# Projected features kept in PSUM and read there by the vector engine, with single-buffered transpose and projection banks and a new wait scheme

A Trainium2 kernel in raw Bass, reviewed for correctness before it was run.

## The reference

~~~python
import numpy as np
import jax
import jax.numpy as jnp
def _softmax(x, axis=-1):
    return jax.nn.softmax(x, axis=axis)
def _gelu(x):
    return jax.nn.gelu(x, approximate=True)
def _silu(x):
    return jax.nn.silu(x)
def _sigmoid(x):
    return jax.nn.sigmoid(x)
def _layernorm(x, axis=-1, eps=1e-05):
    m = jnp.mean(x, axis=axis, keepdims=True)
    v = jnp.var(x, axis=axis, keepdims=True)
    return (x - m) / jnp.sqrt(v + eps)
def _scatter_add(tgt, idx, src, axis=0):
    return tgt.at[idx].add(src)
def _segment_sum(src, seg, n):
    return jax.ops.segment_sum(src, seg, n)
kernel_name = 'mk_rec_standalone_d1_rec_r8_e301df'
def setup_inputs(seed: int=0):
    np.random.seed(seed)
    _w = jnp.asarray
    def _rec_inputs():
        import jax
        import jax.numpy as jnp
        _rk = jax.random.key(seed)
        r_x = -0.000392918 + 0.999932 * jax.random.normal(jax.random.fold_in(_rk, 1), (2048, 32, 64), jnp.float32)
        return r_x
    r_x = _rec_inputs()
    def _L0_rec_setup():
        import jax, jax.numpy as jnp
        import numpy as np
        B, F, E = (1024, 32, 64)
        key = jax.random.key(seed)
        k1, k2 = jax.random.split(key)
        x = jax.random.normal(k1, (B, F, E), dtype=jnp.float32)
        W = jax.random.normal(k2, (E, E), dtype=jnp.float32) * (1.0 / np.sqrt(E))
        return {'x': x, 'W': W}
    _L0_rec_all = _L0_rec_setup()
    _L0_rec_in = {k: v for k, v in _L0_rec_all.items() if k in ('W',)}
    del _L0_rec_all
    return {'r_x': r_x, 'L0_rec_W': _L0_rec_in['W']}
def reference(r_x, L0_rec_W):
    import jax
    import jax.numpy as jnp
    def _L0_rec_ref(x, W):
        import jax, jax.numpy as jnp
        import numpy as np
        B, F, E = (1024, 32, 64)
        f = x.shape[1]
        i_idx, j_idx = jnp.triu_indices(f, k=1)
        xw = jnp.einsum('bfe,ed->bfd', x, W)
        return xw[:, i_idx, :] * x[:, j_idx, :]
    y = _L0_rec_ref(r_x, L0_rec_W)
    return y
_drawn_inputs = setup_inputs
def setup_inputs(seed=0):
    import zlib
    import numpy as np
    out = dict(_drawn_inputs(seed))
    spreads = {}
    factors = {}
    for name, (base, spread) in spreads.items():
        noise = np.random.default_rng([zlib.crc32(name.encode()), seed]).standard_normal(out[name].shape)
        drawn = base * np.exp(spread * noise) if base else spread * noise
        out[name] = jnp.asarray(drawn.astype(out[name].dtype))
    for name, factor in factors.items():
        out[name] = (out[name] * factor).astype(out[name].dtype)
    return out
~~~

## The kernel before

This version passed the check below.

~~~python
from contextlib import ExitStack
import concourse.bass as bass
from concourse import mybir
ALU = mybir.AluOpType
F32 = mybir.dt.float32
LANES = 128
ROWS = 4
XBUFS = 2
GROUP = 8
FIRST = 4
CUTS = (0, 165, 330, 496)
CHUNKS = len(CUTS) - 1
ALIGN = 256
def pair_pieces(F):
    chunks = [[] for _ in range(CHUNKS)]
    at = 0
    for i in range(F - 1):
        j = i + 1
        while j < F:
            c = next(c for c in range(CHUNKS) if at < CUTS[c + 1])
            n = min(F - j, CUTS[c + 1] - at)
            chunks[c].append((i, j, n, at - CUTS[c]))
            at += n
            j += n
    return chunks
def pairwise_interaction_kernel(nc: bass.Bass, x: bass.AP, W: bass.AP, out: bass.AP):
    B, F, E = x.shape
    PAIRS = F * (F - 1) // 2
    TILES = B // LANES
    LOADS = TILES // ROWS
    GROUPS = F // GROUP
    PAIRED = GROUP // 2
    SLOT = max(CUTS[c + 1] - CUTS[c] for c in range(CHUNKS))
    chunks = pair_pieces(F)
    assert B % (LANES * ROWS) == 0 and CUTS[-1] == PAIRS
    assert 2 * E == LANES and F % GROUP == 0 and GROUP == 2 * FIRST and PAIRED * LANES == 512
    x_loads = x.rearrange("(g p r) f e -> g p r f e", p=LANES, r=ROWS)
    out_tiles = out.rearrange("(g p r) q e -> g r p (q e)", p=LANES, r=ROWS)
    with ExitStack() as ctx:
        def sb(name, shape):
            return ctx.enter_context(nc.sbuf_tensor(name, shape, F32))
        def psum(name, shape):
            return ctx.enter_context(nc.psum_tensor(name, shape, F32))
        def sem(name):
            return ctx.enter_context(nc.semaphore(name))
        skew = -(-nc.sbuf_base // 32) * 32 % ALIGN
        if skew:
            sb("skew", [LANES, (ALIGN - skew) // 4])
        x_sb = [sb(f"x_sb{n}", [LANES, ROWS, F, E]) for n in range(XBUFS)]
        xw_first = [sb(f"xw_first{n}", [LANES, GROUP, E]) for n in range(2)]
        xw_rest = sb("xw_rest", [LANES, F - GROUP, E])
        out_ring = [sb(f"out_ring{n}", [LANES, SLOT * E]) for n in range(CHUNKS)]
        W_sb = sb("W_sb", [LANES, E])
        identity = sb("identity", [LANES, LANES])
        xT_sb = [sb(f"xT_sb{n}", [LANES, PAIRED, LANES]) for n in range(2)]
        xwT_sb = [sb(f"xwT_sb{n}", [LANES, PAIRED, LANES]) for n in range(2)]
        xT_ps = [psum(f"xT_ps{n}", [LANES, PAIRED, LANES]) for n in range(2)]
        xwT_ps = [[psum(f"xwT_ps{n}_{odd}", [LANES, PAIRED, LANES]) for odd in range(2)] for n in range(2)]
        xw_ps = [psum(f"xw_ps{n}", [LANES, GROUP, E]) for n in range(2)]
        W_landed = [sem(f"W_landed{odd}") for odd in range(2)]
        identity_zeroed = sem("identity_zeroed")
        identity_ready = sem("identity_ready")
        x_landed = [[sem(f"x_landed{n}_{r}") for r in range(ROWS if n == 0 else 1)] for n in range(LOADS)]
        transposed = sem("transposed")
        xT_copied = sem("xT_copied")
        first_projected = sem("first_projected")
        projected = [sem(f"projected{odd}") for odd in range(2)]
        xwT_copied = sem("xwT_copied")
        turned_back = sem("turned_back")
        xw_copied = sem("xw_copied")
        chunk_ready = sem("chunk_ready")
        stored = [sem(f"stored{n}") for n in range(CHUNKS)]
        block = ctx.enter_context(nc.Block())
        @block.gpsimd
        def _(pool):
            nc.gpsimd.memset(identity[:], 0.0).then_inc(identity_zeroed, 1)
            pool.wait_ge(identity_zeroed, 1)
            nc.gpsimd.affine_select(out=identity[:], in_=identity[:], compare_op=ALU.not_equal, fill=1.0,
                                    base=0, pattern=[[-1, LANES]], channel_multiplier=1).then_inc(identity_ready, 1)
        @block.sync
        def _(sp):
            for r in range(ROWS):
                sp.dma_start(x_sb[0][:, r], x_loads[0, :, r]).then_inc(x_landed[0][r], 16)
                if r == 0:
                    sp.dma_start(W_sb[E:, :], W).then_inc(W_landed[1], 16)
            for g in range(1, XBUFS):
                sp.dma_start(x_sb[g][:], x_loads[g]).then_inc(x_landed[g][0], 16)
            for t in range(TILES):
                g, r = divmod(t, ROWS)
                for c in range(CHUNKS):
                    sp.wait_ge(chunk_ready, t * CHUNKS + c + 1)
                    q0, q1 = CUTS[c], CUTS[c + 1]
                    sp.dma_start(out_tiles[g, r, :, q0 * E:q1 * E],
                                 out_ring[c][:, 0:(q1 - q0) * E]).then_inc(stored[c], 16)
            for slot in range(CHUNKS):
                sp.wait_ge(stored[slot], 16 * TILES)
        groups = [(t, g) for t in range(TILES) for g in range(GROUPS)][1:]
        def xw_of(t, g):
            return xw_first[t % 2][:] if g == 0 else xw_rest[:, (g - 1) * GROUP:g * GROUP, :]
        @block.tensor
        def _(pe):
            def transpose_pairs(t, f, n, to):
                load, r = divmod(t, ROWS)
                buf = load % XBUFS
                if f == 0 and r < len(x_landed[load]):
                    pe.wait_ge(x_landed[load][r], 16)
                for m in range(n):
                    two = x_sb[buf][:, r, f + 2 * m:f + 2 * m + 2, :].rearrange("p f e -> p (f e)")
                    last = nc.tensor.transpose(to[:, m, :], two, identity[:])
                last.then_inc(transposed, 1)
            def project_first(half):
                pe.wait_ge(xT_copied, half + 1)
                for m in range(FIRST // 2):
                    for odd in range(2):
                        rows = slice(odd * E, (odd + 1) * E)
                        last = nc.tensor.matmul(xwT_ps[half][odd][:, m, 0:E], xT_sb[half][rows, m, :],
                                                W_sb[rows, :], start=True, stop=True)
                last.then_inc(first_projected, 1)
            def transpose_group(s):
                t, g = groups[s]
                pe.wait_ge(xT_copied, s + 1)
                transpose_pairs(t, g * GROUP, PAIRED, xT_ps[s % 2])
            def project_group(s):
                pe.wait_ge(xT_copied, s + 3)
                if s < 2:
                    pe.wait_ge(xw_copied, s + 1)
                else:
                    pe.wait_ge(xwT_copied, s - 1)
                for odd in range(2):
                    rows = slice(odd * E, (odd + 1) * E)
                    nc.tensor.matmul(xwT_ps[s % 2][odd][rows, :, :], W_sb[rows, :], xT_sb[s % 2][rows, :, :],
                                     start=True, stop=True).then_inc(projected[odd], 1)
            def turn_back_group(s):
                pe.wait_ge(xwT_copied, s + 1)
                if s >= 2:
                    pe.wait_ge(xw_copied, s + 1)
                for m in range(PAIRED):
                    two = xw_ps[s % 2][:, 2 * m:2 * m + 2, :].rearrange("p f e -> p (f e)")
                    last = nc.tensor.transpose(two, xwT_sb[s % 2][:, m, :], identity[:])
                last.then_inc(turned_back, 1)
            pe.wait_ge(identity_ready, 1)
            for half in range(2):
                transpose_pairs(0, half * FIRST, FIRST // 2, xT_ps[half])
            for odd in range(2):
                pe.wait_ge(W_landed[odd], 16)
            for half in range(2):
                project_first(half)
            transpose_group(0)
            for s in range(len(groups)):
                if s + 1 < len(groups):
                    transpose_group(s + 1)
                project_group(s)
                if s > 0:
                    turn_back_group(s - 1)
            turn_back_group(len(groups) - 1)
        @block.scalar
        def _(act):
            def copy_first(half):
                act.wait_ge(first_projected, half + 1)
                for odd in range(2):
                    last = nc.scalar.copy(xw_first[0][:, half * FIRST + odd:(half + 1) * FIRST:2, :],
                                          xwT_ps[half][odd][:, 0:FIRST // 2, 0:E])
                last.then_inc(xw_copied, 1)
            def copy_xT(s):
                act.wait_ge(transposed, s + 3)
                nc.scalar.copy(xT_sb[s % 2][:], xT_ps[s % 2][:]).then_inc(xT_copied, 1)
            def copy_xwT(s):
                for odd in range(2):
                    rows = slice(odd * E, (odd + 1) * E)
                    act.wait_ge(projected[odd], s + 1)
                    last = nc.scalar.copy(xwT_sb[s % 2][rows, :, :], xwT_ps[s % 2][odd][rows, :, :])
                last.then_inc(xwT_copied, 1)
            def copy_xw(s):
                t, g = groups[s]
                if g == 1 and t > 0:
                    act.wait_ge(chunk_ready, t * CHUNKS)
                    done, r = divmod(t - 1, ROWS)
                    if r == ROWS - 1 and done + XBUFS < LOADS:
                        act.dma_start(x_sb[done % XBUFS][:], x_loads[done + XBUFS]).then_inc(
                            x_landed[done + XBUFS][0], 16)
                act.wait_ge(turned_back, s + 1)
                nc.scalar.copy(xw_of(t, g), xw_ps[s % 2][:]).then_inc(xw_copied, 1)
            act.dma_start(W_sb[0:E, :], W).then_inc(W_landed[0], 16)
            for half in range(2):
                act.wait_ge(transposed, half + 1)
                nc.scalar.copy(xT_sb[half][:, 0:FIRST // 2, :], xT_ps[half][:, 0:FIRST // 2, :]).then_inc(xT_copied, 1)
            for half in range(2):
                copy_first(half)
            copy_xT(0)
            for s in range(len(groups)):
                if s + 1 < len(groups):
                    copy_xT(s + 1)
                copy_xwT(s)
                if s > 0:
                    copy_xw(s - 1)
            copy_xw(len(groups) - 1)
        @block.vector
        def _(dve):
            for t in range(TILES):
                load, r = divmod(t, ROWS)
                buf = load % XBUFS
                for c in range(CHUNKS):
                    if t > 0:
                        dve.wait_ge(stored[c], 16 * t)
                    slot = out_ring[c][:].rearrange("p (q e) -> p q e", e=E)
                    for i, j, n, place in chunks[c]:
                        if i == 0 and r < len(x_landed[load]):
                            dve.wait_ge(x_landed[load][r], 16)
                        if j == i + 1 and t == 0 and i in (0, FIRST):
                            dve.wait_ge(xw_copied, i // FIRST + 1)
                        elif j == i + 1 and i % GROUP == 0:
                            dve.wait_ge(xw_copied, t * GROUPS + i // GROUP + 2)
                        one = xw_of(t, i // GROUP)[:, i % GROUP:i % GROUP + 1, :]
                        last = nc.vector.tensor_tensor(
                            slot[:, place:place + n, :], one.to_broadcast([LANES, n, E]),
                            x_sb[buf][:, r, j:j + n, :], ALU.mult)
                    last.then_inc(chunk_ready, 1)
def kernel(r_x, L0_rec_W):
    import numpy as _np
    import concourse.bacc as _bacc
    from concourse import mybir as _mybir
    from concourse.bass_utils import run_bass_kernel_spmd as _run
    nc = _bacc.Bacc("TRN2", target_bir_lowering=False, num_devices=1)
    arrays, args = {}, []
    for name, a in (("x", r_x), ("W", L0_rec_W)):
        a = _np.ascontiguousarray(a)
        arrays[f"in_{name}_dram"] = a
        args.append(nc.dram_tensor(f"in_{name}_dram", a.shape, _mybir.dt.from_np(a.dtype), kind="ExternalInput").ap())
    batch, features, width = arrays["in_x_dram"].shape
    out = nc.dram_tensor("out_dram", (batch, features * (features - 1) // 2, width), _mybir.dt.float32,
                         kind="ExternalOutput").ap()
    pairwise_interaction_kernel(nc, *args, out)
    r = _run(nc, [arrays], core_ids=[0])
    return r.results[0]["out_dram"]
~~~

## The change

The change removes the ScalarE copy that moved every finished group of projected features from PSUM to SBUF. The last transpose now leaves its result in a PSUM bank owned by that group, and VectorE multiplies straight from there. To fit eight banks, the transpose and projection staging buffers drop to one copy each, with waits added for their reuse. The reload of x moves to its own step on the ScalarE queue.

~~~diff
--- before.py
+++ after.py
@@ -46,18 +46,17 @@
         skew = -(-nc.sbuf_base // 32) * 32 % ALIGN
         if skew:
             sb("skew", [LANES, (ALIGN - skew) // 4])
         x_sb = [sb(f"x_sb{n}", [LANES, ROWS, F, E]) for n in range(XBUFS)]
-        xw_first = [sb(f"xw_first{n}", [LANES, GROUP, E]) for n in range(2)]
-        xw_rest = sb("xw_rest", [LANES, F - GROUP, E])
         out_ring = [sb(f"out_ring{n}", [LANES, SLOT * E]) for n in range(CHUNKS)]
         W_sb = sb("W_sb", [LANES, E])
         identity = sb("identity", [LANES, LANES])
         xT_sb = [sb(f"xT_sb{n}", [LANES, PAIRED, LANES]) for n in range(2)]
         xwT_sb = [sb(f"xwT_sb{n}", [LANES, PAIRED, LANES]) for n in range(2)]
-        xT_ps = [psum(f"xT_ps{n}", [LANES, PAIRED, LANES]) for n in range(2)]
-        xwT_ps = [[psum(f"xwT_ps{n}_{odd}", [LANES, PAIRED, LANES]) for odd in range(2)] for n in range(2)]
-        xw_ps = [psum(f"xw_ps{n}", [LANES, GROUP, E]) for n in range(2)]
+        xT_ps = psum("xT_ps", [LANES, PAIRED, LANES])
+        xwT_ps = [psum(f"xwT_ps{odd}", [LANES, PAIRED, LANES]) for odd in range(2)]
+        xw_first = [psum(f"xw_first{n}", [LANES, GROUP, E]) for n in range(2)]
+        xw_rest = [psum(f"xw_rest{n}", [LANES, GROUP, E]) for n in range(1, GROUPS)]
         W_landed = [sem(f"W_landed{odd}") for odd in range(2)]
         identity_zeroed = sem("identity_zeroed")
         identity_ready = sem("identity_ready")
         x_landed = [[sem(f"x_landed{n}_{r}") for r in range(ROWS if n == 0 else 1)] for n in range(LOADS)]
@@ -65,10 +64,10 @@
         xT_copied = sem("xT_copied")
         first_projected = sem("first_projected")
         projected = [sem(f"projected{odd}") for odd in range(2)]
         xwT_copied = sem("xwT_copied")
+        first_copied = sem("first_copied")
         turned_back = sem("turned_back")
-        xw_copied = sem("xw_copied")
         chunk_ready = sem("chunk_ready")
         stored = [sem(f"stored{n}") for n in range(CHUNKS)]
         block = ctx.enter_context(nc.Block())
         @block.gpsimd
@@ -95,53 +94,58 @@
             for slot in range(CHUNKS):
                 sp.wait_ge(stored[slot], 16 * TILES)
         groups = [(t, g) for t in range(TILES) for g in range(GROUPS)][1:]
         def xw_of(t, g):
-            return xw_first[t % 2][:] if g == 0 else xw_rest[:, (g - 1) * GROUP:g * GROUP, :]
+            return xw_first[t % 2] if g == 0 else xw_rest[g - 1]
         @block.tensor
         def _(pe):
-            def transpose_pairs(t, f, n, to):
+            def transpose_pairs(t, f, n):
                 load, r = divmod(t, ROWS)
                 buf = load % XBUFS
                 if f == 0 and r < len(x_landed[load]):
                     pe.wait_ge(x_landed[load][r], 16)
                 for m in range(n):
                     two = x_sb[buf][:, r, f + 2 * m:f + 2 * m + 2, :].rearrange("p f e -> p (f e)")
-                    last = nc.tensor.transpose(to[:, m, :], two, identity[:])
+                    last = nc.tensor.transpose(xT_ps[:, m, :], two, identity[:])
                 last.then_inc(transposed, 1)
             def project_first(half):
                 pe.wait_ge(xT_copied, half + 1)
+                if half > 0:
+                    pe.wait_ge(first_copied, half)
                 for m in range(FIRST // 2):
                     for odd in range(2):
                         rows = slice(odd * E, (odd + 1) * E)
-                        last = nc.tensor.matmul(xwT_ps[half][odd][:, m, 0:E], xT_sb[half][rows, m, :],
-                                                W_sb[rows, :], start=True, stop=True)
+                        last = nc.tensor.matmul(xwT_ps[odd][:, m, 0:E], xT_sb[half][rows, m, :], W_sb[rows, :],
+                                                start=True, stop=True)
                 last.then_inc(first_projected, 1)
             def transpose_group(s):
                 t, g = groups[s]
-                pe.wait_ge(xT_copied, s + 1)
-                transpose_pairs(t, g * GROUP, PAIRED, xT_ps[s % 2])
+                pe.wait_ge(xT_copied, s + 2)
+                transpose_pairs(t, g * GROUP, PAIRED)
             def project_group(s):
                 pe.wait_ge(xT_copied, s + 3)
-                if s < 2:
-                    pe.wait_ge(xw_copied, s + 1)
+                if s == 0:
+                    pe.wait_ge(first_copied, 2)
                 else:
-                    pe.wait_ge(xwT_copied, s - 1)
+                    pe.wait_ge(xwT_copied, s)
                 for odd in range(2):
                     rows = slice(odd * E, (odd + 1) * E)
-                    nc.tensor.matmul(xwT_ps[s % 2][odd][rows, :, :], W_sb[rows, :], xT_sb[s % 2][rows, :, :],
+                    nc.tensor.matmul(xwT_ps[odd][rows, :, :], W_sb[rows, :], xT_sb[s % 2][rows, :, :],
                                      start=True, stop=True).then_inc(projected[odd], 1)
             def turn_back_group(s):
+                t, g = groups[s]
                 pe.wait_ge(xwT_copied, s + 1)
-                if s >= 2:
-                    pe.wait_ge(xw_copied, s + 1)
+                if g == 1 and t > 0:
+                    pe.wait_ge(chunk_ready, t * CHUNKS)
                 for m in range(PAIRED):
-                    two = xw_ps[s % 2][:, 2 * m:2 * m + 2, :].rearrange("p f e -> p (f e)")
+                    two = xw_of(t, g)[:, 2 * m:2 * m + 2, :].rearrange("p f e -> p (f e)")
                     last = nc.tensor.transpose(two, xwT_sb[s % 2][:, m, :], identity[:])
                 last.then_inc(turned_back, 1)
             pe.wait_ge(identity_ready, 1)
             for half in range(2):
-                transpose_pairs(0, half * FIRST, FIRST // 2, xT_ps[half])
+                if half > 0:
+                    pe.wait_ge(xT_copied, half)
+                transpose_pairs(0, half * FIRST, FIRST // 2)
             for odd in range(2):
                 pe.wait_ge(W_landed[odd], 16)
             for half in range(2):
                 project_first(half)
@@ -158,43 +162,43 @@
             def copy_first(half):
                 act.wait_ge(first_projected, half + 1)
                 for odd in range(2):
                     last = nc.scalar.copy(xw_first[0][:, half * FIRST + odd:(half + 1) * FIRST:2, :],
-                                          xwT_ps[half][odd][:, 0:FIRST // 2, 0:E])
-                last.then_inc(xw_copied, 1)
+                                          xwT_ps[odd][:, 0:FIRST // 2, 0:E])
+                last.then_inc(first_copied, 1)
             def copy_xT(s):
                 act.wait_ge(transposed, s + 3)
-                nc.scalar.copy(xT_sb[s % 2][:], xT_ps[s % 2][:]).then_inc(xT_copied, 1)
+                if s >= 2:
+                    for odd in range(2):
+                        act.wait_ge(projected[odd], s - 1)
+                else:
+                    act.wait_ge(first_projected, s + 1)
+                nc.scalar.copy(xT_sb[s % 2][:], xT_ps[:]).then_inc(xT_copied, 1)
             def copy_xwT(s):
+                if s >= 2:
+                    act.wait_ge(turned_back, s - 1)
                 for odd in range(2):
                     rows = slice(odd * E, (odd + 1) * E)
                     act.wait_ge(projected[odd], s + 1)
-                    last = nc.scalar.copy(xwT_sb[s % 2][rows, :, :], xwT_ps[s % 2][odd][rows, :, :])
+                    last = nc.scalar.copy(xwT_sb[s % 2][rows, :, :], xwT_ps[odd][rows, :, :])
                 last.then_inc(xwT_copied, 1)
-            def copy_xw(s):
-                t, g = groups[s]
-                if g == 1 and t > 0:
-                    act.wait_ge(chunk_ready, t * CHUNKS)
-                    done, r = divmod(t - 1, ROWS)
-                    if r == ROWS - 1 and done + XBUFS < LOADS:
-                        act.dma_start(x_sb[done % XBUFS][:], x_loads[done + XBUFS]).then_inc(
-                            x_landed[done + XBUFS][0], 16)
-                act.wait_ge(turned_back, s + 1)
-                nc.scalar.copy(xw_of(t, g), xw_ps[s % 2][:]).then_inc(xw_copied, 1)
+            def reload(load):
+                act.wait_ge(chunk_ready, (load - XBUFS + 1) * ROWS * CHUNKS)
+                act.dma_start(x_sb[load % XBUFS][:], x_loads[load]).then_inc(x_landed[load][0], 16)
             act.dma_start(W_sb[0:E, :], W).then_inc(W_landed[0], 16)
             for half in range(2):
                 act.wait_ge(transposed, half + 1)
-                nc.scalar.copy(xT_sb[half][:, 0:FIRST // 2, :], xT_ps[half][:, 0:FIRST // 2, :]).then_inc(xT_copied, 1)
+                nc.scalar.copy(xT_sb[half][:, 0:FIRST // 2, :], xT_ps[:, 0:FIRST // 2, :]).then_inc(xT_copied, 1)
             for half in range(2):
                 copy_first(half)
             copy_xT(0)
             for s in range(len(groups)):
                 if s + 1 < len(groups):
                     copy_xT(s + 1)
                 copy_xwT(s)
-                if s > 0:
-                    copy_xw(s - 1)
-            copy_xw(len(groups) - 1)
+                t, g = groups[s]
+                if g == 3 and t > 0 and t % ROWS == 0 and t // ROWS + XBUFS - 1 < LOADS:
+                    reload(t // ROWS + XBUFS - 1)
         @block.vector
         def _(dve):
             for t in range(TILES):
                 load, r = divmod(t, ROWS)
@@ -206,11 +210,11 @@
                     for i, j, n, place in chunks[c]:
                         if i == 0 and r < len(x_landed[load]):
                             dve.wait_ge(x_landed[load][r], 16)
                         if j == i + 1 and t == 0 and i in (0, FIRST):
-                            dve.wait_ge(xw_copied, i // FIRST + 1)
+                            dve.wait_ge(first_copied, i // FIRST + 1)
                         elif j == i + 1 and i % GROUP == 0:
-                            dve.wait_ge(xw_copied, t * GROUPS + i // GROUP + 2)
+                            dve.wait_ge(turned_back, t * GROUPS + i // GROUP)
                         one = xw_of(t, i // GROUP)[:, i % GROUP:i % GROUP + 1, :]
                         last = nc.vector.tensor_tensor(
                             slot[:, place:place + n, :], one.to_broadcast([LANES, n, E]),
                             x_sb[buf][:, r, j:j + n, :], ALU.mult)
~~~

## The check

The check is the build for the chip, then a run in the instruction-level simulator with its race detector on. The run must end, and the outputs must be finite and agree with the reference within bounds. The ways it can end:

A. it passes
B. a data race: two accesses to the same memory (SBUF, PSUM or DRAM) that nothing orders, a PSUM bank conflict among them
C. a semaphore race: a wait that different increments can meet, or an increment or clear that is not ordered with a wait and can change what the wait sees
D. deadlock or hang: instructions wait on each other for ever, whether the build finds the cycle, the simulator stops, or the run times out
E. NaN or inf turns up in an output or on the way
F. wrong values: finite, but they differ from the reference by more than the check allows
G. a read of memory that was never written or still holds another tile's data, or an access out of bounds
H. the build refuses the kernel: no space, an operand or instruction that the hardware rules do not allow, or a check of the builder such as low-precision accumulation
I. the chip stops the program with an error

## The review, before the run

**Space.** Each PSUM tensor is 512 fp32 per partition, exactly one 2 KiB bank. `xT_ps` takes 1, `xwT_ps` 2, `xw_first` 2 and `xw_rest` 3, which makes 8 of 8. SBUF use shrinks.

**Counts, with s = 4t+g-1.** `transposed` and `xT_copied` reach s+3 after group s. `projected[odd]`, `xwT_copied` and `turned_back` reach s+1.

- `xT_ps`: `pe.wait_ge(xT_copied, s + 2)` is the copy of group s-1. The second half of the prologue waits for `xT_copied` 1. Safe.
- `xT_sb[s % 2]`: the copy waits for `projected[odd]` at s-1, which is `project_group(s-2)`. For s = 0 and 1 it waits for `first_projected` s+1. Safe.
- `xwT_ps`: `project_group(s)` waits for `xwT_copied` s, the copy of s-1. Group 0 waits for `first_copied` 2, and `project_first(1)` waits for `first_copied` 1. Safe.
- `xwT_sb[s % 2]`: `act.wait_ge(turned_back, s - 1)` covers `turn_back_group(s-2)`. Safe.
- `xw_rest`: `turn_back_group` for g = 1 waits for `chunk_ready` at 3t, so tile t-1 is consumed. Groups 2 and 3 follow in PE order. Safe.
- `xw_first[t % 2]`, written by PE for t >= 1: the g = 1 wait of tile t-1 already proved that tile t-2 was finished. Safe.
- VectorE's `dve.wait_ge(turned_back, t * GROUPS + i // GROUP)` equals s+1 for (t, g). Safe.
- `x_sb`: `reload(2)` waits for `chunk_ready` 12 and `reload(3)` for 24, which end tiles 3 and 7. PE reads of those tiles precede their `turned_back`, on which VectorE waited. Safe.

**Deadlock.** ACT's `copy_xwT(s)` needs `turn_back_group(s-2)`, which PE issues in iteration s-1. PE's wait on `chunk_ready` needs only the groups of the previous tile. At s = 18, `copy_xwT(18)` has already required `turned_back` 17, whose g = 1 wait saw `chunk_ready` 12, so the reload cannot block. No cycle found.

**Semaphores.** Each compute semaphore has one incrementing engine, and each load of x has its own semaphore or set of semaphores. Stores to one ring slot are chained through `stored[c]` and `chunk_ready`.

**Rules and numerics.** VectorE takes one PSUM and one SBUF input. ScalarE's new write to PSUM is fp32. The arithmetic is unchanged.

**The place that deserves the least trust is `xw_first[0]` in tile 0.** It used to be SBUF and is now one PSUM bank. `copy_first(0)` writes features 0–3 and raises `first_copied` to 1. VectorE then passes `dve.wait_ge(first_copied, i // FIRST + 1)` with i = 0 and reads that bank for i = 0..3. Those reads are 31, 30, 29 and 28 pairs of 64 elements; the first alone is 1984 elements, about 2 µs at one per cycle.

The same increment releases `project_first(1)` on PE, which is only four small matmuls. ACT then runs `copy_first(1)`, writing `xw_first[0][:, half * FIRST + odd:(half + 1) * FIRST:2, :]`, features 4–7, on all 128 partitions. ACT waits only for `first_projected` 2, and nothing makes it wait for VectorE.

The bytes are disjoint, but the bank and all four quadrants are the same. The Trainium skill's PSUM page says a ScalarE write and a VectorE read in one bank × quadrant collide even at disjoint columns, and must be guarded by bank. The old half-by-half handoff was sound in SBUF. Here the two accesses are unordered and very likely overlap in time.

Making VectorE wait for `first_copied` 2 before i = 0, or giving the halves different banks, would order them. The remaining doubt is whether the detector judges ScalarE against VectorE by bank or only by bytes.

Chances: A 18%, B 75%, C 1%, D 1%, E 0.5%, F 1.5%, G 1%, H 1.5%, I 0.5%.

Forecast: B

## The result

The version failed with a data race.

~~~text
PsumBankConflict: PSUM bank conflict (core 0): Activation WRITE(xw_first0) and the earlier DVE READ(xw_first0) both use PSUM bank 3, partitions 0-31, and nothing orders them: the earlier instruction is DVE instruction #4 and engine Activation is only synchronized with DVE instructions through #0. Two engines may not access one 2048-byte PSUM bank within the same 32-partition quadrant at the same time, reads included and whether or not their bytes overlap (here partitions 0-127 on DVE and 0-127 on Activation): the bank is one single-ported RAM per partition and the hardware does not arbitrate. On trn2 the NEFF runs to completion and NRT reports TRAINIUM_NC_ERROR_TYPE_PSUM_COLLISION (NRT_EXEC_COMPLETED_WITH_ERR, code 1004), a colliding read can return corrupted data and a colliding Activation or DVE write is mostly dropped; measured for every pairing of a PE write, an Activation read or write and a DVE read or write in one block, clean across quadrants and across banks. Order the two with a semaphore wait, or put them on different banks. (neuron-cc's scheduler fences such pairs, in a pass concourse does not run; Tile serializes the accesses to each PSUM bank.)
Prior Instruction I-1676 : DVE TensorTensor out=[dt.float32@out_ring0_set+5760:[[10624, 128], [1, 1792]]] in=[dt.float32@xw_first0_set+192:[[512, 128], [0, 28], [1, 64]], dt.float32@x_sb0_set+256:[[8192, 128], [1, 1792]]] op=AluOpType.mult 
Current Instruction I-1100 : ACT TensorCopy wait:S[first_projected]>=2 out=[dt.float32@xw_first0_set+256:[[512, 128], [128, 2], [1, 64]]] in=[dt.float32@xwT_ps0_set:[[512, 128], [128, 2], [1, 64]]] 
~~~

## The repair

A later version passed the same check. Against the failing version:

~~~diff
--- before.py
+++ after.py
@@ -96,6 +96,9 @@
         groups = [(t, g) for t in range(TILES) for g in range(GROUPS)][1:]
         def xw_of(t, g):
             return xw_first[t % 2] if g == 0 else xw_rest[g - 1]
+        def xw_row(t, i):
+            bank = xw_first[1] if t == 0 and FIRST <= i < GROUP else xw_of(t, i // GROUP)
+            return bank[:, i % GROUP:i % GROUP + 1, :]
         @block.tensor
         def _(pe):
             def transpose_pairs(t, f, n):
@@ -136,6 +139,8 @@
                 pe.wait_ge(xwT_copied, s + 1)
                 if g == 1 and t > 0:
                     pe.wait_ge(chunk_ready, t * CHUNKS)
+                elif g == 0 and t == 1:
+                    pe.wait_ge(chunk_ready, 2)
                 for m in range(PAIRED):
                     two = xw_of(t, g)[:, 2 * m:2 * m + 2, :].rearrange("p f e -> p (f e)")
                     last = nc.tensor.transpose(two, xwT_sb[s % 2][:, m, :], identity[:])
@@ -162,7 +167,7 @@
             def copy_first(half):
                 act.wait_ge(first_projected, half + 1)
                 for odd in range(2):
-                    last = nc.scalar.copy(xw_first[0][:, half * FIRST + odd:(half + 1) * FIRST:2, :],
+                    last = nc.scalar.copy(xw_first[half][:, half * FIRST + odd:(half + 1) * FIRST:2, :],
                                           xwT_ps[odd][:, 0:FIRST // 2, 0:E])
                 last.then_inc(first_copied, 1)
             def copy_xT(s):
@@ -214,7 +219,7 @@
                             dve.wait_ge(first_copied, i // FIRST + 1)
                         elif j == i + 1 and i % GROUP == 0:
                             dve.wait_ge(turned_back, t * GROUPS + i // GROUP)
-                        one = xw_of(t, i // GROUP)[:, i % GROUP:i % GROUP + 1, :]
+                        one = xw_row(t, i)
                         last = nc.vector.tensor_tensor(
                             slot[:, place:place + n, :], one.to_broadcast([LANES, n, E]),
                             x_sb[buf][:, r, j:j + n, :], ALU.mult)
~~~

## Which parts matter

Each of these was run through the same check:

- only the part of the repair at lines 99 to 99 (from `@block.tensor`) of the failing version: failed with a data race, as before
- only the part of the repair at lines 139 to 139 (from `for m in range(PAIRED):`) of the failing version: failed with a data race, as before
- only the part of the repair at lines 165 to 165 (from `last = nc.scalar.copy(xw_first[0][:, half * FIRST + odd:(half + 1) * F`) of the failing version: read memory that it had not written, or went out of bounds ("RuntimeError: Attempt to read data for psum tensor xw_first0 (id: 4) accessed memory that's uninitialized")
- the repair without its part at lines 139 to 139 (from `for m in range(PAIRED):`) of the failing version: failed with a data race ("PsumBankConflict: PSUM bank conflict (core 0): PE WRITE(xw_first1) and the earlier DVE READ(xw_first1) both use PSUM bank 4, partitions 0-31, and nothing orders them: the earlier instruction is DVE instruction #9 and engine PE is only synchronized with DVE instructions through #0. Two engines may not access one 2048-byte PSUM bank within the same 32-partition quadrant at the same time, reads included and whether or not their bytes overlap (here partitions 0-127 on DVE and 0-127 on PE): the bank is one single-ported RAM per partition and the hardware does")
- the repair without its part at lines 165 to 165 (from `last = nc.scalar.copy(xw_first[0][:, half * FIRST + odd:(half + 1) * F`) of the failing version: failed with a data race, as before
- the repair without its part at lines 217 to 217 (from `one = xw_of(t, i // GROUP)[:, i % GROUP:i % GROUP + 1, :]`) of the failing version: read memory that it had not written, or went out of bounds ("RuntimeError: Attempt to read data for psum tensor xw_first0 (id: 4) accessed memory that's uninitialized")

## Why

**The fault.** In the passing version `xw_first[0]` was an SBUF tensor, and tile 0 handed it over in two halves. The change declares it as `psum(f"xw_first{n}", [LANES, GROUP, E])`, which is 8 × 64 fp32 = 2048 bytes per partition, one whole bank. The half-by-half handoff stayed. Its halves have disjoint bytes, but they now share a bank on all 128 partitions.

**Order of events in tile 0.**

- `copy_first(0)` writes features 0–3 and raises `first_copied` to 1.
- That lets VectorE pass `dve.wait_ge(first_copied, i // FIRST + 1)` at i = 0 and read the bank for i = 0 to 3.
- It also lets PE pass `pe.wait_ge(first_copied, half)` and run `project_first(1)`, which raises `first_projected` to 2.
- ScalarE then starts `copy_first(1)`, which writes features 4–7 into the same bank after waiting only for `first_projected`.

**The message, decoded.** The VectorE read is at `xw_first0_set+192`. 192 = 3 × 64, so it is feature 3, with 28 pairs. Its output offset 5760 = 90 × 64, and 31 + 30 + 29 = 90, so it is the fourth VectorE instruction of tile 0. The ScalarE write is at offset 256 = 4 × 64 and waits for `first_projected` 2. It is the `odd` = 0 copy of `copy_first(1)`.

"Only synchronized with DVE instructions through #0" follows from the waits. Before this copy ScalarE waits only on PE, and PE has waited on nothing that VectorE increments.

No existing VectorE semaphore could help. The first `chunk_ready` comes after chunk 0, whose pairs 118–144 belong to i = 4, and those need `first_copied` 2. A ScalarE wait on it here would deadlock (not run).

**The repair.** `copy_first` now writes `xw_first[half]`, so the second half goes to another bank. This removes the shared bank, and without this line the race stays. It is a cure: the two accesses may still overlap in time, but on different banks.

The other parts make that move valid.

- `xw_row` and `one = xw_row(t, i)` send tile 0's reads of features 4–7 to `xw_first[1]`. Without the call, VectorE reads features of `xw_first0` that nothing has written, as two runs show. The helper alone changes nothing.
- `pe.wait_ge(chunk_ready, 2)` guards the new use of `xw_first[1]`, which PE overwrites for tile 1, group 0. Without it PE's write conflicts with DVE instruction #9. Counting tile 0's pieces, chunk 0 has six and chunk 1 begins with the rest of i = 5, then i = 6 and i = 7. So #9 is i = 7, the last read of that bank in tile 0, and it lies in chunk 1, so `chunk_ready` 2 covers it. Alone, this wait does not touch the original race.

A smaller alternative is to make VectorE wait for `first_copied` 2 at i = 0, giving up the early start (not run). The runs do not show how long the accesses overlap on hardware.

## On a chip

Yes, it can do harm if the accesses overlap in time. The Trainium skill's page "PSUM — Partial Sum Buffer" reports that a ScalarE write and a VectorE read of one bank and quadrant raise `PSUM_COLLISION` (status 1004) even at disjoint columns, and that colliding reads mostly return wrong data. No chip run of this kernel is shown.

## The review in hindsight

The review was right. The step that decided it was to notice that `xw_first[0]` had become one PSUM bank while tile 0 still filled it in two halves, and that `copy_first(1)` waits "only for `first_projected` 2". The accesses it named include both instructions that the tool later reported, and its remaining doubt, whether the detector judges by bank or by bytes, was settled in favour of the bank.

The second of its two suggested fixes was too short. It says that "giving the halves different banks, would order them". Different banks do not order the accesses; they make order unnecessary. The move also needs two things that the review does not mention: tile 0's reads must be redirected, and PE must wait before it overwrites `xw_first[1]`.

The review's own argument for that bank, "the g = 1 wait of tile t-1 already proved that tile t-2 was finished", is empty at t = 1, because the g = 1 wait applies only for t > 0. That was harmless while tile 0 left `xw_first[1]` alone.

## What to carry to other kernels

When a buffer moves from SBUF to PSUM, check every handoff of part of it again: accesses by two engines to disjoint bytes still conflict if they share a bank and a 32-partition quadrant and nothing orders them. For each early-release semaphore, ask whether the producer's next write goes to the bank that the released consumer is still reading. When data moves to another bank to avoid this, redirect its readers and recheck who next overwrites that bank, since a bank that was free before may now need a wait.
